# A change to a kernel

A Trainium2 kernel in raw Bass. Each change is traced through the code before it is run; then its result is given, and at the end why.

## The inputs

From the reference program:

~~~python
kernel_name = 'mk_xattn_ffn_d2_seqx_r4_4a14dd'
~~~

The reference program's inputs, by name, type and shape:

~~~text
x: float32 [8, 256, 512]
ctx_1024: float32 [8, 256, 256]
mask_BxS2_bf1: bool [8, 256]
L0_xattn_Wq: float32 [512, 2048]
L0_xattn_Wk: float32 [256, 2048]
L0_xattn_Wv: float32 [256, 2048]
L0_xattn_Wo: float32 [2048, 512]
L0_xattn_gq: float32 [128]
L0_xattn_gk: float32 [128]
L0_ffn_gate_w: float32 [2048, 512]
L0_ffn_gate_b: float32 [2048]
L0_ffn_val_w: float32 [2048, 512]
L0_ffn_val_b: float32 [2048]
L0_ffn_out_w: float32 [512, 2048]
L0_ffn_out_b: float32 [512]
L1_xattn_Wq: float32 [512, 2048]
L1_xattn_Wk: float32 [256, 1024]
L1_xattn_Wv: float32 [256, 1024]
L1_xattn_Wo: float32 [2048, 512]
L1_ffn_lut: float32 [16]
L1_ffn_gate_idx: int32 [1376, 512]
L1_ffn_up_idx: int32 [1376, 512]
L1_ffn_down_idx: int32 [512, 1376]
~~~

## The kernel

This version passes the check below. Parts that the changes do not touch are left out, as marked.

~~~python
from contextlib import ExitStack
import concourse.bass as bass
from concourse import mybir
F32, F16, BF16 = mybir.dt.float32, mybir.dt.float16, mybir.dt.bfloat16
I32, U8 = mybir.dt.int32, mybir.dt.uint8
ALU = mybir.AluOpType
ACT = mybir.ActivationFunctionType
AX = mybir.AxisListType.X
RMAX = bass.bass_isa.ReduceOp.max
RADD = bass.bass_isa.ReduceOp.add
ds = bass.ds
P = 128
T, D = 2048, 512
B, S = 8, 256
C = 256
# ... lines 16 to 18 left out
NT, KD, KC, ST = T // P, D // P, C // P, S // P
# ... lines 20 to 26 left out
HI, LO = 0, 1
ROUND = 12582912.0
MASKED = 1e30
X_UP = 2.0 ** 10
# ... lines 31 to 33 left out
Q_DOWN = 2.0 ** -18
KV_DOWN = 2.0 ** -21
# ... lines 36 to 41 left out
    def sb(self, name, shape, dt=F32):
        return self.enter_context(self.nc.sbuf_tensor(f"{self.stage}_{name}", shape, dt))
# ... lines 44 to 55 left out
def power_scales(dve, link, scale, inverse, greatest):
    bits = scale.bitcast(I32)
# ... lines 58 to 69 left out
def settle(eng, passed):
    eng.sem_inc(passed, 1)
def load_inputs(nc, io, g):
    with Scope(nc, "load") as s:
# ... lines 74 to 80 left out
        s_scale = s.sem("scale")
# ... lines 82 to 91 left out
        def _(act):
# ... lines 93 to 95 left out
            for k in range(KC):
                nc.scalar.activation(g.cT[:, HI, k, :], ctx32[:, k, :], ACT.Copy,
                                     scale=g.ctx_scale[:, 0:1]).then_inc(s_hi, 1)
# ... lines 99 to 132 left out
def normalize_all(nc, g, xT, stage):
    with Scope(nc, stage) as s:
# ... lines 135 to 138 left out
        bank = [s.ps(f"bank{n}", [P, KD, P]) for n in range(2)]
        s_stats, s_aggr, s_var, s_rstd = s.sem("stats"), s.sem("aggr"), s.sem("var"), s.sem("rstd")
        s_passed = s.sem("passed")
# ... lines 142 to 144 left out
        def columns(half, t):
            return xT[:, half, :, ds(t * P, P)]
# ... lines 147 to 153 left out
        def _(dve):
# ... lines 155 to 163 left out
            def center(t, n, free=None):
                if free is not None:
                    dve.wait_ge(s_turned, free)
                nc.vector.tensor_scalar(xn[:, n, :], g.x[:, ds(t, 1), :].rearrange("p a d -> p (a d)"),
                                        mean_var[:, ds(t, 1), 0], rstd[:, ds(t, 1)],
# ... lines 169 to 182 left out
        def _(pe):
            def turn(t, n, free=None):
                pe.wait_ge(s_xn, t + 1)
                if free is not None:
                    pe.wait_ge(s_lo, free)
                for k in range(KD):
                    mm = nc.tensor.transpose(bank[n][:, k, :], xn[:, n, k * P:(k + 1) * P], g.ident32[:, :])
                mm.then_inc(s_turned, 1)
            turn(0, 0)
            turn(1, 1)
            with pe.Fori(1, NT // 2) as i:
                for n in range(2):
                    turn(2 * i + n, n, 2 * i + n - 1)
        @block.scalar
        def _(act):
            with act.Fori(0, NT // 2) as i:
                for n in range(2):
                    act.wait_ge(s_turned, 2 * i + n + 1)
                    settle(act, s_passed)
                    nc.scalar.activation(columns(HI, 2 * i + n), bank[n][:, :, :], ACT.Copy,
                                         scale=X_UP).then_inc(s_hi, 1)
def attention(nc, io, g, layer):
    rms = layer == 0
    KV = HG if rms else HG // 2
    WK = KV * P
    NI = NG * B
    pieces = [KD, KC * WK // 512, KC * WK // 512, HG]
    starts = [sum(pieces[:n]) for n in range(5)]
    NP = starts[4]
    LOOK, PER_LOOK, PER_SPLIT = (4, 3, 4) if rms else (5, 2, 5)
    AHEAD = 1 if rms else 2
    with Scope(nc, f"l{layer}x") as top:
        xT = top.sb("xT", [P, 2, KD, T], F16)
        W = top.sb("W", [P, 2, 2, NP * 512], F16)
# ... lines 217 to 226 left out
        if rms:
            natural = s.sb("natural", [P, 4, HG, P])
            square = s.sb("square", [P, 2, HG, P])
            sums = s.sb("sums", [P, 4, HG])
            variance = s.sb("variance", [P, 4, HG])
            root = s.sb("root", [P, 4, HG])
            rnorm = s.sb("rnorm", [P, 4, HG])
        else:
# ... lines 235 to 241 stand in the diff
        negmax = s.sb("negmax", [P, HG, ST])
        bias = s.sb("bias", [P, HG, ST])
        rowsum = s.sb("rowsum", [P, HG, ST])
        recip = s.sb("recip", [P, HG, ST])
        recip2 = s.sb("recip2", [P, HG, ST])
        proj_ps = [s.ps(f"proj{n}", [P, 512]) for n in range(2)]
        turn_ps = [s.ps(f"turn{n}", [P, 512]) for n in range(2)]
        score_ps = [s.ps(f"score{n}", [P, ST, S]) for n in range(2)]
        out_ps = [s.ps(f"out{n}", [P, 512]) for n in range(2)]
        s_passed = s.sem("passed")
# ... lines 252 to 254 left out
        s_turned, s_qk_hi, s_qk_lo, s_v_hi, s_v_lo = (s.sem(n) for n in ("turned", "qk_hi", "qk_lo", "v_hi", "v_lo"))
        s_score, s_masked, s_max, s_bias, s_exp, s_recip, s_recip2, s_norm = (
            s.sem(n) for n in ("score", "masked", "max", "bias", "exp", "recip", "recip2", "norm"))
        s_pt, s_pt_hi, s_pt_lo, s_att, s_att_hi, s_att_lo, s_y, s_x = (
# ... lines 259 to 261 left out
        PREP = 4 + 4 + 4 + (9 if rms else 6)
        def w_piece(par, part, n, a=0, b=512):
            return W[:, ds(par, 1), part, n * 512 + a:n * 512 + b].rearrange("p a c -> p (a c)")
        def w_q(par, part, k, a=0, b=512):
            return w_piece(par, part, starts[0] + k, a, b)
        def w_kv(par, part, which, k, a=0, b=WK):
# ... lines 268 to 274 stand in the diff
            m = n - 2
            if m < 0:
                m, a = m + NPROJ, a - 1
            if rms:
                if m < 4:
# ... lines 280 to 282 left out
            elif m < 3:
                pe.wait_ge(s_qk_lo, 3 * a + m + 1)
            else:
                pe.wait_ge(s_v_lo, a + 1)
        def xt(part, k, b, tt=None):
            if tt is None:
                return xT[:, part, k, ds(b * S, S)]
            return xT[:, part, k, ds(b * S + tt * P, P)]
        def ct(part, k, b, tt=None):
            if tt is None:
                return g.cT[:, part, k, ds(b * S, S)]
            return g.cT[:, part, k, ds(b * S + tt * P, P)]
        def pe_project(pe, a, b, par, n):
            free_proj(pe, a, n)
            out = proj_ps[n % 2]
            if rms:
                tt = n % 2
                if n < 2:
                    mm = exact_product(pe, out[:, :], lambda p, k: xt(p, k, b, tt), lambda p, k: w_q(par, p, k), KD)
# ... lines 302 to 313 stand in the diff
                                       lambda p, k: ct(p, k, b), KC)
            else:
                for tt in range(ST):
                    mm = exact_product(pe, out[:, tt * WK:(tt + 1) * WK], lambda p, k: ct(p, k, b, tt),
                                       lambda p, k: w_kv(par, p, 2, k), KC)
            mm.then_inc(s_proj, 1)
        def pe_turn_qk(pe, a, n):
            pe.wait_ge(s_natural, 4 * a + (2 if n < 2 else 4))
            if n < 2:
                pe.wait_ge(s_pt_lo, 4 * a - 2 + n)
            else:
                pe.wait_ge(s_qk_lo, 4 * a + n - 1)
            for h in range(2):
                for tt in range(ST):
                    mm = nc.tensor.transpose(turn_ps[n % 2][:, h * S + tt * P:h * S + (tt + 1) * P],
                                             natural[:, 2 * (n // 2) + tt, 2 * (n % 2) + h, :], g.ident32[:, :])
# ... lines 330 to 337 stand in the diff
                                   lambda p, k: qT[:, buf(qT, i), p, h, tt * P:(tt + 1) * P].rearrange("p a c -> p (a c)"),
                                   lambda p, k: kT[:, buf(kT, i), p, h * KV // HG, :].rearrange("p a c -> p (a c)"), 1)
            mm.then_inc(s_score, 1)
        def pe_turn_probs(pe, i, h):
            pe.wait_ge(s_norm, 4 * i + h + 1)
            if rms:
                if h < 2:
                    pe.wait_ge(s_qk_lo, 4 * i + 3 + h)
                else:
                    pe.wait_ge(s_pt_lo, 4 * i + h - 1)
            else:
                pe.wait_ge(s_pt_lo, 4 * i + h - 1)
            for kt in range(ST):
                for qt in range(ST):
# ... lines 352 to 354 left out
        def pe_values(pe, i, pair):
            if pair == 0:
                pe.wait_ge(s_v_lo, (2 if rms else 1) * (i + 1))
            pe.wait_ge(s_x, 2 * i - 1 + pair)
            def product(heads, out, value, prob):
                for ready, parts in ((s_pt_hi, ((HI, HI), (LO, HI))), (s_pt_lo, ((HI, LO),))):
                    pe.wait_ge(ready, 4 * i + heads)
                    mm = exact_product(pe, out, value, prob, ST, ready is s_pt_hi, ready is s_pt_lo, parts)
                return mm
            if rms:
# ... lines 365 to 371 stand in the diff
                             lambda p, k: probsT[:, p, pair, k, :, :].rearrange("p h q -> p (h q)"))
            mm.then_inc(s_att, 1)
        def pe_output(pe, i, tt, par, pairs=(0, 1)):
            def product(pair, first, last, parts):
                return exact_product(pe, out_ps[tt][:, :],
                                     lambda p, k: oT[:, p, 2 * pair + k, tt * P:(tt + 1) * P],
                                     lambda p, k: w_piece(par, p, starts[3] + 2 * pair + k), 2, first, last, parts)
            if 0 in pairs:
                pe.wait_ge(s_att_lo, 2 * i + tt + 1)
                product(0, True, False, ((HI, HI), (HI, LO), (LO, HI)))
            if 1 in pairs:
                pe.wait_ge(s_att_hi, 2 * i + 2)
                product(1, False, False, ((HI, HI), (HI, LO)))
                pe.wait_ge(s_att_lo, 2 * i + 2)
                product(1, False, True, ((LO, HI),)).then_inc(s_y, 1)
        def pe_body(pe, i, parB, bA, parA, new_weights=None):
            a = i + 1
# ... lines 389 to 423 stand in the diff
                pe_scores(pe, i, 2)
                A(0)
                pe_turn_probs(pe, i, 1)
                pe_scores(pe, i, 3)
                A(1)
# ... lines 429 to 439 stand in the diff
                pe_output(pe, i, 1, parB)
        def act_exp(act, i, h, parB):
            act.wait_ge(s_bias, 4 * i + h + 1)
            act.wait_ge(s_pt, 4 * i + h - 1)
            if not rms:
                settle(act, s_passed)
            for qt in range(ST):
                src = score_ps[h % 2][:, qt, :] if rms else masked[:, h % 2, qt, :]
                ins = nc.scalar.activation(probs[:, h % 2, qt, :], src, ACT.Exp, bias=bias[:, h, qt:qt + 1],
                                           scale=g.coef0[:, 0:1] if rms else factor[:, ds(parB, 1), 4],
                                           accum_out=rowsum[:, h, qt:qt + 1])
            ins.then_inc(s_exp, 1)
        def act_square(act, a, n):
            act.wait_ge(s_proj, 6 * a + n + 1)
            act.wait_ge(s_sum, 4 * a + n - 1)
            nc.scalar.activation(square[:, n % 2, :, :].rearrange("p h c -> p (h c)"), proj_ps[n % 2][:, :],
                                 ACT.Square).then_inc(s_square, 1)
        def probsT_of(part, h):
            return probsT[:, part, h // 2, :, h % 2, :]
        def act_probsT(act, i, h):
            act.wait_ge(s_pt, 4 * i + h + 1)
            act.wait_ge(s_att, 2 * i - 1 + h // 2)
            nc.scalar.activation(probsT_of(HI, h), turn_ps[h % 2][:, :].rearrange("p (k q) -> p k q", k=ST),
                                 ACT.Copy).then_inc(s_pt_hi, 1)
        def act_attention(act, i, pair):
            act.wait_ge(s_att, 2 * i + pair + 1)
# ... lines 466 to 474 stand in the diff
                act.wait_ge(s_turned, 4 * a + n + 1)
                act.wait_ge(s_score, 4 * a)
                nc.scalar.activation(qk_part(a, HI, n), turn_ps[n % 2][:, :], ACT.Copy,
                                     scale=1.0 if n < 2 else g.gain[:, 0:1]).then_inc(s_qk_hi, 1)
            else:
                act.wait_ge(s_proj, 4 * a + n + 1)
                if not isinstance(a, int):
# ... lines 482 to 501 stand in the diff
            act.wait_ge(s_prep, PREP * (group + 1))
            if not isinstance(group, int):
                act.wait_ge(s_y, 2 * B * (group - 1) + 2)
            settle(act, s_passed)
            nc.scalar.activation(W[:, ds(par, 1), HI, ds(n * 512, 512)].rearrange("p a c -> p (a c)"),
                                 stage[:, ds(n * 512, 512)], ACT.Copy,
# ... lines 508 to 544 stand in the diff
                if A:
                    act_qk(act, a, 0)
                act_probsT(act, i, 1)
                act_exp(act, i, 3, parB)
                if A:
                    act_qk(act, a, 1)
                    act_qk(act, a, 2)
                act_probsT(act, i, 2)
                act_attention(act, i, 0)
                act_probsT(act, i, 3)
                if A:
                    act_exp(act, a, 0, parA)
                    act_v(act, a, 0)
                act_attention(act, i, 1)
                if A:
                    act_exp(act, a, 1, parA)
                if extra:
                    extra()
        def dve_bias(dve, i, h, b, parB):
            dve.wait_ge(s_score, 4 * i + h + 1)
            if rms:
                nc.vector.tensor_reduce(negmax[:, h, :], score_ps[h % 2][:, :, :], AX, ALU.max,
                                        negate=True).then_inc(s_max, 1)
            else:
                dve.wait_ge(s_exp, 4 * i + h - 1)
                nc.vector.tensor_tensor(masked[:, h % 2, :, :], score_ps[h % 2][:, :, :],
                                        g.mask_add[:, ds(b * S, S)].unsqueeze(1).broadcast_to([P, ST, S]),
                                        ALU.add).then_inc(s_masked, 1)
                dve.wait_ge(s_masked, 4 * i + h + 1)
                nc.vector.tensor_reduce(negmax[:, h, :], masked[:, h % 2, :, :], AX, ALU.max,
                                        negate=True).then_inc(s_max, 1)
            dve.wait_ge(s_max, 4 * i + h + 1)
            dve.wait_ge(s_exp, 4 * i + h - 3)
            nc.vector.tensor_scalar(bias[:, h, :], negmax[:, h, :],
                                    g.coef0[:, 0:1] if rms else factor[:, ds(parB, 1), 4],
                                    None, ALU.mult).then_inc(s_bias, 1)
        def dve_recip(dve, i, h, b):
            dve.wait_ge(s_exp, 4 * i + h + 1)
            dve.wait_ge(s_norm, 4 * i + h - 3)
            if rms:
                nc.vector.reciprocal(recip[:, h, :], rowsum[:, h, :]).then_inc(s_recip, 1)
            else:
                nc.vector.reciprocal(recip2[:, h, :], rowsum[:, h, :]).then_inc(s_recip2, 1)
                dve.wait_ge(s_recip2, 4 * i + h + 1)
                nc.vector.tensor_scalar(recip[:, h, :], recip2[:, h, :], g.any_valid[:, ds(b, 1)], None,
                                        ALU.mult).then_inc(s_recip, 1)
        def dve_sum(dve, a, n, par):
            dve.wait_ge(s_square, 4 * a + n + 1)
            nc.vector.tensor_reduce(sums[:, n, :], square[:, n % 2, :, :], AX, ALU.add).then_inc(s_sum, 1)
            dve.wait_ge(s_sum, 4 * a + n + 1)
            nc.vector.tensor_scalar(variance[:, n, :], sums[:, n, :], factor[:, ds(par, 1), n // 2], EPS,
                                    ALU.mult, ALU.add).then_inc(s_var, 1)
        def dve_natural(dve, a, n, par):
            dve.wait_ge(s_root, 4 * a + n + 1)
            nc.vector.tensor_scalar(rnorm[:, n, :], root[:, n, :], factor[:, ds(par, 1), 2 + n // 2], None,
                                    ALU.mult).then_inc(s_rnorm, 1)
            dve.wait_ge(s_rnorm, 4 * a + n + 1)
            dve.wait_ge(s_turned, 4 * a - 2 + 2 * (n // 2))
            nc.vector.tensor_tensor(natural[:, n, :, :], proj_ps[n % 2][:, :].rearrange("p (h c) -> p h c", h=HG),
                                    rnorm[:, n, :].unsqueeze(2).broadcast_to([P, HG, P]),
                                    ALU.mult).then_inc(s_natural, 1)
        def dve_probsT(dve, i, h):
            dve.wait_ge(s_pt_hi, 4 * i + h + 1)
            nc.vector.tensor_tensor(probsT_of(LO, h), turn_ps[h % 2][:, :].rearrange("p (k q) -> p k q", k=ST),
                                    probsT_of(HI, h), ALU.subtract).then_inc(s_pt_lo, 1)
        def dve_attention(dve, i, pair):
            dve.wait_ge(s_att_hi, 2 * i + pair + 1)
            hp = slice(2 * pair, 2 * pair + 2)
            nc.vector.scalar_tensor_tensor(out=oT[:, LO, hp, :].rearrange("p h q -> p (h q)"), in0=out_ps[pair][:, :],
                                           scalar=ATT_DOWN, in1=oT[:, HI, hp, :].rearrange("p h q -> p (h q)"),
                                           op0=ALU.mult, op1=ALU.subtract).then_inc(s_att_lo, 1)
        def dve_qk(dve, a, n):
            dve.wait_ge(s_qk_hi, QKL * a + n + 1)
            src = turn_ps[n % 2] if rms else proj_ps[n % 2]
# ... lines 619 to 625 stand in the diff
            dve.wait_ge(s_v_hi, NV * a + n + 1)
            nc.vector.scalar_tensor_tensor(out=v_part(a, LO, n), in0=proj_ps[(NPROJ - NV + n) % 2][:, :],
                                           scalar=KV_DOWN, in1=v_part(a, HI, n),
                                           op0=ALU.mult, op1=ALU.subtract).then_inc(s_v_lo, 1)
        def dve_output(dve, i, tt, b, par):
            dve.wait_ge(s_y, 2 * i + tt + 1)
            dve.wait_ge(s_x, 2 * i)
            xt_ = g.x[:, ds(2 * b + tt, 1), :].rearrange("p a d -> p (a d)")
            nc.vector.scalar_tensor_tensor(out=xt_, in0=out_ps[tt][:, :], scalar=factor[:, ds(par, 1), 5],
                                           in1=xt_, op0=ALU.mult, op1=ALU.add).then_inc(s_x, 1)
        def look(dve, group, n):
            dve.wait_ge(s_stage, 64 * (group + 1))
            nc.vector.tensor_reduce(tops[:, ds(n, 1)], stage[:, ds(n * 512, 512)], AX, ALU.max,
                                    apply_absolute_value=True).then_inc(s_look, 1)
        def prepare_scales(dve, group, par):
# ... lines 641 to 653 left out
            def f(n):
                return factor[:, ds(par, 1), n]
            ctx_inv = g.ctx_inv[:, 0:1]
            link(nc.vector.tensor_scalar(f(5), inv4[:, 2:3], ctx_inv, 1.0 / KV_DOWN, ALU.mult, ALU.mult))
            link(nc.vector.tensor_scalar(f(5), f(5), inv4[:, 3:4], None, ALU.mult))
            if rms:
# ... lines 660 to 666 left out
            else:
                link(nc.vector.tensor_scalar(f(6), inv4[:, 0:1], inv4[:, 1:2], None, ALU.mult))
                link(nc.vector.tensor_scalar(f(7), f(6), ctx_inv, 1.0 / KV_DOWN, ALU.mult, ALU.mult))
                link(nc.vector.tensor_scalar(f(4), f(7), 1.0 / Q_DOWN / X_UP / float(P) ** 0.5, None, ALU.mult))
                link(nc.vector.tensor_scalar(f(6), f(6), 1.0, None, ALU.mult))
            settle(dve, s_passed)
        def split_lo(dve, group, par, n, done):
            dve.wait_ge(s_whi, done)
            nc.vector.scalar_tensor_tensor(out=W[:, ds(par, 1), LO, ds(n * 512, 512)].rearrange("p a c -> p (a c)"),
                                           in0=stage[:, ds(n * 512, 512)], scalar=piece_scale[:, ds(n, 1)],
                                           in1=W[:, ds(par, 1), HI, ds(n * 512, 512)].rearrange("p a c -> p (a c)"),
                                           op0=ALU.mult, op1=ALU.subtract).then_inc(s_wlo, 1)
        def dve_body(dve, i, b, parB, bA, parA, extra=None):
            a = i + 1
            A = bA is not None
# ... lines 682 to 732 stand in the diff
                dve_recip(dve, i, 3, b)
                if A:
                    dve_qk(dve, a, 2)
                dve_probsT(dve, i, 2)
                dve_attention(dve, i, 0)
                if A:
                    dve_bias(dve, a, 0, bA, parA)
                dve_probsT(dve, i, 3)
                if A:
                    dve_bias(dve, a, 1, bA, parA)
                    dve_recip(dve, a, 0, bA)
                    dve_v(dve, a, 0)
                dve_attention(dve, i, 1)
                if A:
                    dve_recip(dve, a, 1, bA)
                if extra:
                    extra()
                dve_output(dve, i, 0, b, parB)
                dve_output(dve, i, 1, b, parB)
        def pool_norm(pool, i, h):
            pool.wait_ge(s_recip, 4 * i + h + 1)
            settle(pool, s_passed)
            for qt in range(ST):
# ... lines 756 to 758 left out
        def pool_root(pool, a, n):
            pool.wait_ge(s_var, 4 * a + n + 1)
            nc.gpsimd.tensor_tensor(root[:, n, :], variance[:, n, :], g.minus_half[:, 0:HG],
                                    ALU.pow).then_inc(s_root, 1)
        def pool_body(pool, i, A):
# ... lines 764 to 776 stand in the diff
        def pool_tops(pool, group):
            pool.wait_ge(s_look, NP * (group + 1))
            settle(pool, s_passed)
            nc.gpsimd.partition_all_reduce(all_tops[:, :], tops[:, :], P, RMAX).then_inc(s_tops, 1)
        primed = {"pe": ((s_proj, NPROJ), (s_turned, 4), (s_score, 4), (s_pt, 4), (s_att, 2), (s_y, 2)),
                  "act": ((s_square, 4), (s_pt_hi, 4), (s_qk_hi, QKL), (s_v_hi, NV), (s_exp, 4), (s_att_hi, 2)),
                  "dve": ((s_sum, 4), (s_var, 4), (s_rnorm, 4), (s_natural, 4), (s_qk_lo, QKL), (s_v_lo, NV),
                          (s_pt_lo, 4), (s_att_lo, 2), (s_x, 2), (s_masked, 4), (s_max, 4), (s_bias, 4),
# ... lines 785 to 802 left out
        def _(sp):
            def load(group):
                wq, wk, wv, wo = io["wq"][layer], io["wk"][layer], io["wv"][layer], io["wo"][layer]
                for m, (w, width) in enumerate(((wq, HG * P), (wk, WK), (wv, WK))):
                    rows = KD if m == 0 else KC
                    sp.dma_start(stage[:, starts[m] * 512:starts[m + 1] * 512].rearrange("p (k c) -> p k c", k=rows),
                                 w.rearrange("(k p) n -> p k n", p=P)[:, :, ds(group * width, width)]).then_inc(s_stage, 16)
                sp.dma_start(stage[:, starts[3] * 512:].rearrange("p (k c) -> p k c", k=HG),
                             wo.rearrange("(h p) n -> p h n", p=P)[:, ds(group * HG, HG), :]).then_inc(s_stage, 16)
# ... lines 812 to 817 left out
        def _(pe):
# ... lines 819 to 822 left out
            if rms:
                for n in range(4):
                    pe_turn_qk(pe, 1, n)
            pe_scores(pe, 1, 0)
            pe_scores(pe, 1, 1)
            def body(i, b, parB, bA, parA, _, hg=None):
                pe_body(pe, i, parB, bA, parA, None if hg is None else (hg + 2) * NP)
            groups(pe, body)
        @block.scalar
        def _(act):
# ... lines 833 to 835 left out
            if rms:
                for n in range(4):
                    act_square(act, 1, n)
                act_v(act, 1, 0)
                act_v(act, 1, 1)
            for n in range(QKL):
                act_qk(act, 1, n)
            if not rms:
                act_v(act, 1, 0)
            act_exp(act, 1, 0, 0)
            act_exp(act, 1, 1, 0)
            def body(i, b, parB, bA, parA, extra, hg=None):
                act_body(act, i, parB, bA is not None, parA, extra)
# ... lines 849 to 853 left out
        def _(dve):
# ... lines 855 to 860 left out
            if rms:
                for n in range(4):
                    dve_sum(dve, 1, n, 0)
                    dve_natural(dve, 1, n, 0)
                dve_v(dve, 1, 0)
                dve_v(dve, 1, 1)
            for n in range(QKL):
                dve_qk(dve, 1, n)
            if not rms:
                dve_v(dve, 1, 0)
            for h in range(2):
                dve_bias(dve, 1, h, 0, 0)
            for h in range(2):
                dve_recip(dve, 1, h, 0)
            def body(i, b, parB, bA, parA, extra, hg=None):
                dve_body(dve, i, b, parB, bA, parA, extra)
# ... lines 877 to 886 left out
        def _(pool):
            prime(pool, "pool")
            pool_tops(pool, 0)
            if rms:
                for n in range(4):
                    pool_root(pool, 1, n)
            pool_norm(pool, 1, 0)
            pool_norm(pool, 1, 1)
            def body(i, b, parB, bA, parA, _, hg=None):
                pool_body(pool, i, bA is not None)
            groups(pool, body, prepare=lambda group: pool_tops(pool, group))
def ffn0(nc, io, g):
    MATS = ("gate_wT", "val_wT", "out_wT")
    with Scope(nc, "f0") as s:
        w = s.sb("w", [P, 3, KD * F0], BF16)
        gamma = s.sb("gamma", [P, 4])
        with Scope(nc, "f0w") as q:
            raw = q.sb("raw", [P, 3, KD * F0])
            part = q.sb("part", [P, 3, 4])
# ... lines 906 to 909 left out
            s_part, s_part1, s_sum, s_dve, s_below, s_w = (
                q.sem(n) for n in ("part", "part1", "sum", "dve", "below", "w"))
# ... lines 912 to 926 left out
            def _(dve):
                link = Chain(dve, s_dve)
                def measure(m):
                    for k in range(4):
                        dve.wait_ge(s_load[4 * m + k], 16)
                        nc.vector.tensor_reduce(part[:, m, k:k + 1], raw[:, m, k * F0:(k + 1) * F0], AX, ALU.add,
                                                apply_absolute_value=True).then_inc(s_part, 1)
                    dve.wait_ge(s_part, 4 * m + 4)
                    nc.vector.tensor_reduce(part1[:, m:m + 1], part[:, m, :], AX, ALU.add).then_inc(s_part1, 1)
# ... lines 936 to 980 left out
        turn_ps = [s.ps(f"turn{n}", [P, 8, P], BF16) for n in range(2)]
# ... lines 982 to 987 left out
        s_passed = s.sem("passed")
# ... lines 989 to 996 left out
        def x_tile(t):
            return g.x[:, ds(t - 1, 1), :].rearrange("p a d -> p (a d)")
# ... lines 999 to 1007 left out
        def _(dve):
# ... lines 1009 to 1011 left out
            def input_side(t, done):
                nc.vector.bn_stats(stats[:, :], x_tile(t)).then_inc(s_stats, 1)
                dve.wait_ge(s_stats, t + 1)
                settle(dve, s_passed)
# ... lines 1016 to 1024 left out
                for n in range(2):
                    nc.vector.tensor_scalar(small[:, ds(4 + 2 * (t % 2) + n, 1)] if not isinstance(t, int) else
# ... lines 1027 to 1032 left out
            def fac(t, n):
                return small[:, ds(4 + 2 * (t % 2) + n, 1)]
# ... lines 1035 to 1103 left out
        def _(pool):
            def root(t):
                pool.wait_ge(s_aggr, t + 1)
                settle(pool, s_passed)
# ... lines 1108 to 1125 left out
        def _(act):
            prime(act, "act")
            act.wait_ge(s_magic, 1)
            def xturn(t):
                act.wait_ge(s_xt, t + 1)
                if not isinstance(t, int):
                    act.wait_ge(s_val, 4 * t - 4)
                settle(act, s_passed)
                nc.scalar.activation(xqT[:, ds(t % 2, 1), :, :].rearrange("p a k t -> p (a k t)"),
# ... lines 1135 to 1140 left out
            def rounded(t):
                act.wait_ge(s_hs, t + 1)
                for c in range(4):
                    act.wait_ge(s_hq, 4 * t - 3 + c)
                    nc.scalar.activation(hi_[:, c * 512:(c + 1) * 512], hid[:, c * 512:(c + 1) * 512], ACT.Identity,
                                         bias=magic[:, 0:1], scale=small[:, 10:11]).then_inc(s_hi, 1)
# ... lines 1147 to 1161 left out
        def _(pe):
# ... lines 1163 to 1168 left out
            def up(t):
                pe.wait_ge(s_xqT, t + 1)
                for c in range(4):
                    for m, (bank, ready, free) in enumerate(((gate_ps, s_gate, s_pre), (val_ps, s_val, s_v))):
                        pe.wait_ge(free, 4 * t + c - 1)
                        for k in range(KD):
                            mm = nc.tensor.matmul(bank[c % 2][:, :],
                                                  xqT[:, ds(t % 2, 1), k, :].rearrange("p a t -> p (a t)"),
# ... lines 1177 to 1203 left out
def ffn1(nc, io, g):
    NBLK = T // 512
    with Scope(nc, "f1") as s:
        gu = s.sb("gu", [P, 2, 2 * KD, F1P], F16)
        dn = s.sb("dn", [P, 2, NF, D], F16)
        xT = s.sb("xT", [P, 2, KD, T], F16)
# ... lines 1210 to 1213 left out
        with Scope(nc, "f1w") as q:
            lut = q.sb("lut", [P, LUT])
            lut_hi16 = q.sb("lut_hi16", [P, LUT], F16)
            lut_parts = q.sb("lut_parts", [P, 2, LUT])
            diag = q.sb("diag", [P, 2, LUT, P], F16)
            lut_top = q.sb("lut_top", [P, 1])
            idx = q.sb("idx", [P, 4, CW], I32)
            idx16 = q.sb("idx16", [P, 2, 4, CW], F16)
            hot = q.sb("hot", [P, RING, CW], F16)
            own_hot = q.sb("own_hot", [P, 2, CW], F16)
# ... lines 1224 to 1228 left out
            s_whi, s_alo, s_ahi, s_zero, s_passed = (q.sem(n) for n in ("whi", "alo", "ahi", "zero", "passed"))
# ... lines 1230 to 1232 left out
            def rows_of(r, j):
                return F1 - (NF - 1) * P if isinstance(r, int) and r == LAST and j == rest - 1 else P
            def cols_of(gate_up):
                return CW if gate_up else D
            def target(r, gate_up, part, j):
                if gate_up:
                    return gu[:, part, ds(2 * r + j // 2, 1), (j % 2) * CW:(j % 2 + 1) * CW].rearrange(
                        "p a (h c) -> p (a h) c", h=2)
                return dn[0:rows_of(r, j), part, 4 * (r - GU_ROUNDS) + j, :].rearrange("p (h c) -> p h c", h=2)
            def each_round(eng, body):
                with eng.Fori(0, GU_ROUNDS // 2) as pair:
                    for n in range(2):
                        body(pair * 2 + n, n, True)
# ... lines 1246 to 1248 left out
            def _(sp):
                def load(r, gate_up):
                    for j in (3, 0, 1, 2):
                        if gate_up:
                            src = io["gu_idxT"][ds((2 * r + j // 2) * P, P), (j % 2) * CW:(j % 2 + 1) * CW]
# ... lines 1254 to 1258 left out
                        if not (isinstance(r, int) and r == 0):
                            sp.wait_ge(s_i16, 4 * (r - 1) + (j + 1) % 4 + 1)
                            settle(sp, s_passed)
# ... lines 1262 to 1274 left out
            def _(act):
                act.sem_inc(s_whi, 4)
                act.sem_inc(s_ahi, 2)
                def convert(r, parity, gate_up):
                    cols = cols_of(gate_up)
                    for j in (3, 0, 1, 2):
                        if isinstance(r, int) and r == LAST and j == 3:
# ... lines 1282 to 1309 left out
                for e in range(LUT):
                    nc.scalar.activation(diag[:, LO, e, :], g.ident32[:, :], ACT.Copy,
                                         scale=lut_parts[:, LO, e:e + 1]).then_inc(s_diag, 1)
# ... lines 1313 to 1426 left out
        def _(pe):
            def block_of(i, first=False):
                for f in range(NF):
                    for m, (bank, ready, free) in enumerate(((gate_ps, s_gate, s_silu), (up_ps, s_up, s_hid))):
                        if not (first and f < 2):
                            pe.wait_ge(free, NF * i + f - 1)
                        exact_product(pe, bank[f % 2][:, :], lambda p, k: gu[:, p, m * KD + k, f * P:(f + 1) * P],
                                      lambda p, k: xT[:, p, k, ds(i * 512, 512)], KD).then_inc(ready, 1)
# ... lines 1435 to 1447 left out
        def _(act):
            def block_of(i, first=False):
                for f in range(NF):
# ... lines 1451 to 1453 left out
                    nc.scalar.activation(silu[:, f % 2, :], gate_ps[f % 2][:, :], ACT.Silu,
                                         scale=fac[:, 2:3]).then_inc(s_silu, 1)
# ... lines 1456 to 1487 left out
        def _(sp):
            out = io["out"].rearrange("(t p) d -> p t d", p=P)
            with sp.Fori(0, NT) as t:
                sp.wait_ge(s_x, t + 1)
                sp.dma_start(out[:, ds(t, 1), :], g.x[:, ds(t, 1), :]).then_inc(s_store, 16)
# ... lines 1493 to 1544 left out
~~~

## The check

Each version is built for the chip and then run in the instruction-level simulator with its race detector on. The run must end, and the outputs must be finite and agree with the reference within bounds. A version can fail by a data race, a semaphore race, a deadlock, NaN or inf, wrong values, a read of memory that it has not written, or a refusal by the build. The simulator fills memory that was never written with NaN and refuses most reads of bytes that still belong to an earlier tile.

## Change 1, to the kernel above

~~~diff
--- before.py
+++ after.py
@@ -235,7 +235,7 @@
             masked = s.sb("masked", [P, 2, ST, S])
         qT = s.sb("qT", [P, AHEAD, 2, HG, S], F16)
         kT = s.sb("kT", [P, AHEAD, 2, KV, S], F16)
-        v = s.sb("v", [P, AHEAD, 2, ST, WK], F16)
+        v = s.sb("v", [P, 2, 2, ST, WK], F16)
         probs = s.sb("probs", [P, 2, ST, S])
         probsT = s.sb("probsT", [P, 2, 2, ST, 2, S], F16)
         oT = s.sb("oT", [P, 2, HG, S], F16)
@@ -268,7 +268,7 @@
             base = starts[which] * 512 + k * WK
             return W[:, ds(par, 1), part, base + a:base + b].rearrange("p a c -> p (a c)")
         def buf(t, par):
-            return ds(par % 2, 1) if AHEAD == 2 else ds(0, 1)
+            return ds(par % 2, 1) if AHEAD == 2 or t is v else ds(0, 1)
         NPROJ = 6 if rms else 4
         NQK = 4
         def free_proj(pe, a, n):
@@ -302,12 +302,12 @@
                 else:
                     mm = exact_product(pe, out[:, :], lambda p, k: ct(p, k, b, tt),
                                        lambda p, k: w_kv(par, p, n // 2, k), KC)
-            elif n < 2:
+            elif n in (0, 2):
                 for h in range(2):
-                    c = (2 * n + h) * P
+                    c = (n + h) * P
                     mm = exact_product(pe, out[:, h * S:(h + 1) * S], lambda p, k: w_q(par, p, k, c, c + P),
                                        lambda p, k: xt(p, k, b), KD)
-            elif n == 2:
+            elif n == 1:
                 for h in range(KV):
                     mm = exact_product(pe, out[:, h * S:(h + 1) * S],
                                        lambda p, k: w_kv(par, p, 1, k, h * P, (h + 1) * P),
@@ -330,8 +330,8 @@
             mm.then_inc(s_turned, 1)
         QKL = NQK if rms else 3
         def pe_scores(pe, i, h):
-            if h == 0:
-                pe.wait_ge(s_qk_lo, QKL * i + QKL)
+            if h % 2 == 0:
+                pe.wait_ge(s_qk_lo, QKL * i + QKL - 1 + h // 2)
             pe.wait_ge(s_exp if rms else s_masked, 4 * i + h - 1)
             for tt in range(ST):
                 mm = exact_product(pe, score_ps[h % 2][:, tt, :],
@@ -365,7 +365,7 @@
                 for h in range(2):
                     c = (2 * pair + h) * P
                     mm = product(2 * pair + h + 1, out_ps[pair][:, h * S:(h + 1) * S],
-                                 lambda p, k: v[:, 0, p, k, c:c + P], lambda p, k: probsT[:, p, pair, k, h, :])
+                                 lambda p, k: v[:, buf(v, i), p, k, c:c + P].rearrange("p a c -> p (a c)"), lambda p, k: probsT[:, p, pair, k, h, :])
             else:
                 mm = product(2 * pair + 2, out_ps[pair][:, :],
                              lambda p, k: v[:, buf(v, i), p, k, pair * P:(pair + 1) * P].rearrange("p a c -> p (a c)"),
@@ -389,35 +389,37 @@
             def A(n):
                 if bA is not None:
                     pe_project(pe, a, bA, parA, n)
-            def next_scores():
-                if bA is not None:
-                    pe_scores(pe, a, 0)
-                    pe_scores(pe, a, 1)
             if new_weights is not None:
                 pe.wait_ge(s_wlo, new_weights)
+            def turn(n):
+                if bA is not None:
+                    pe_turn_qk(pe, a, n)
+            def score(h):
+                if bA is not None:
+                    pe_scores(pe, a, h)
             if rms:
                 A(0)
+                A(1)
                 pe_turn_probs(pe, i, 0)
                 pe_scores(pe, i, 2)
-                A(1)
                 pe_turn_probs(pe, i, 1)
                 pe_scores(pe, i, 3)
                 A(2)
+                pe_values(pe, i, 0)
+                A(3)
                 pe_turn_probs(pe, i, 2)
-                A(3)
-                pe_values(pe, i, 0)
+                pe_output(pe, i, 0, parB, (0,))
+                A(4)
                 pe_turn_probs(pe, i, 3)
-                A(4)
+                turn(0)
+                A(5)
                 pe_values(pe, i, 1)
-                if bA is not None:
-                    pe_turn_qk(pe, a, 0)
-                    pe_turn_qk(pe, a, 1)
-                A(5)
-                if bA is not None:
-                    pe_turn_qk(pe, a, 2)
-                    pe_turn_qk(pe, a, 3)
-                pe_output(pe, i, 0, parB)
-                next_scores()
+                turn(1)
+                turn(2)
+                pe_output(pe, i, 0, parB, (1,))
+                turn(3)
+                score(0)
+                score(1)
                 pe_output(pe, i, 1, parB)
             else:
                 pe_turn_probs(pe, i, 0)
@@ -429,11 +431,9 @@
                 A(2)
                 pe_turn_probs(pe, i, 2)
                 pe_values(pe, i, 0)
-                if bA is not None:
-                    pe_scores(pe, a, 0)
+                score(0)
                 pe_turn_probs(pe, i, 3)
-                if bA is not None:
-                    pe_scores(pe, a, 1)
+                score(1)
                 A(3)
                 pe_values(pe, i, 1)
                 pe_output(pe, i, 0, parB)
@@ -466,9 +466,11 @@
             act.wait_ge(s_y, 2 * i)
             nc.scalar.activation(oT[:, HI, 2 * pair:2 * pair + 2, :].rearrange("p h q -> p (h q)"),
                                  out_ps[pair][:, :], ACT.Copy, scale=ATT_DOWN).then_inc(s_att_hi, 1)
+        def is_q(n):
+            return n < 2 if rms else n != 1
         def qk_part(a, part, n):
-            t = qT if n < 2 else kT
-            h = 2 * (n % 2)
+            t = qT if is_q(n) else kT
+            h = 2 * (n % 2) if rms else n if is_q(n) else 0
             return t[:, buf(t, a), part, h:h + 2, :].rearrange("p a h q -> p (a h q)")
         def act_qk(act, a, n):
             if rms:
@@ -482,20 +484,17 @@
                     act.wait_ge(s_score, 4 * a - 4)
                 settle(act, s_passed)
                 nc.scalar.activation(qk_part(a, HI, n), proj_ps[n % 2][:, :], ACT.Copy,
-                                     scale=Q_DOWN if n < 2 else KV_DOWN).then_inc(s_qk_hi, 1)
+                                     scale=Q_DOWN if is_q(n) else KV_DOWN).then_inc(s_qk_hi, 1)
         def v_part(a, part, n):
             if rms:
-                return v[:, 0, part, n, :]
+                return v[:, buf(v, a), part, n, :].rearrange("p a c -> p (a c)")
             return v[:, buf(v, a), part, :, :].rearrange("p a t c -> p (a t c)")
         NV = 2 if rms else 1
         def act_v(act, a, n):
             act.wait_ge(s_proj, NPROJ * a + NPROJ - NV + n + 1)
-            if rms:
-                act.wait_ge(s_att, 2 * a)
-            elif not isinstance(a, int):
+            if not isinstance(a, int):
                 act.wait_ge(s_att, 2 * a - 2)
-            if not rms:
-                settle(act, s_passed)
+            settle(act, s_passed)
             nc.scalar.activation(v_part(a, HI, n), proj_ps[(NPROJ - NV + n) % 2][:, :], ACT.Copy,
                                  scale=KV_DOWN).then_inc(s_v_hi, 1)
         def split_hi(act, group, par, n):
@@ -508,37 +507,35 @@
                                  scale=piece_scale[:, ds(n, 1)]).then_inc(s_whi, 1)
         def act_body(act, i, parB, A, parA, extra=None):
             a = i + 1
-            def next_exps():
-                if A:
+            if rms:
+                if A:
+                    act_square(act, a, 0)
+                    act_square(act, a, 1)
+                act_probsT(act, i, 0)
+                act_probsT(act, i, 1)
+                act_exp(act, i, 2, parB)
+                if A:
+                    act_square(act, a, 2)
+                act_attention(act, i, 0)
+                if A:
+                    act_square(act, a, 3)
+                act_probsT(act, i, 2)
+                act_exp(act, i, 3, parB)
+                if A:
+                    act_v(act, a, 0)
+                act_probsT(act, i, 3)
+                if A:
+                    act_qk(act, a, 0)
+                    act_v(act, a, 1)
+                act_attention(act, i, 1)
+                if A:
+                    act_qk(act, a, 1)
+                    act_qk(act, a, 2)
+                    act_qk(act, a, 3)
                     act_exp(act, a, 0, parA)
                     act_exp(act, a, 1, parA)
-            if rms:
-                if A:
-                    act_square(act, a, 0)
-                act_probsT(act, i, 0)
-                act_exp(act, i, 2, parB)
-                if A:
-                    act_square(act, a, 1)
-                act_probsT(act, i, 1)
-                act_exp(act, i, 3, parB)
-                if A:
-                    act_square(act, a, 2)
-                act_probsT(act, i, 2)
-                if A:
-                    act_square(act, a, 3)
-                act_attention(act, i, 0)
-                act_probsT(act, i, 3)
-                act_attention(act, i, 1)
-                if A:
-                    act_v(act, a, 0)
-                    act_qk(act, a, 0)
-                    act_qk(act, a, 1)
-                    act_v(act, a, 1)
-                    act_qk(act, a, 2)
-                    act_qk(act, a, 3)
                 if extra:
                     extra()
-                next_exps()
             else:
                 act_probsT(act, i, 0)
                 act_exp(act, i, 2, parB)
@@ -619,7 +616,7 @@
             if rms:
                 scale = 1.0 if n < 2 else g.gain[:, 0:1]
             else:
-                scale = Q_DOWN if n < 2 else KV_DOWN
+                scale = Q_DOWN if is_q(n) else KV_DOWN
             nc.vector.scalar_tensor_tensor(out=qk_part(a, LO, n), in0=src[:, :], scalar=scale, in1=qk_part(a, HI, n),
                                            op0=ALU.mult, op1=ALU.subtract).then_inc(s_qk_lo, 1)
         def dve_v(dve, a, n):
@@ -682,51 +679,51 @@
             if rms:
                 if A:
                     dve_sum(dve, a, 0, parA)
+                    dve_natural(dve, a, 0, parA)
+                    dve_sum(dve, a, 1, parA)
+                dve_bias(dve, i, 2, b, parB)
                 dve_probsT(dve, i, 0)
-                dve_bias(dve, i, 2, b, parB)
-                if A:
-                    dve_natural(dve, a, 0, parA)
+                if A:
+                    dve_natural(dve, a, 1, parA)
+                dve_probsT(dve, i, 1)
                 dve_recip(dve, i, 2, b)
                 if A:
-                    dve_sum(dve, a, 1, parA)
-                dve_probsT(dve, i, 1)
+                    dve_sum(dve, a, 2, parA)
+                dve_attention(dve, i, 0)
                 dve_bias(dve, i, 3, b, parB)
                 if A:
-                    dve_natural(dve, a, 1, parA)
-                    dve_sum(dve, a, 2, parA)
+                    dve_natural(dve, a, 2, parA)
+                    dve_sum(dve, a, 3, parA)
                 dve_recip(dve, i, 3, b)
                 dve_probsT(dve, i, 2)
                 if A:
-                    dve_natural(dve, a, 2, parA)
-                    dve_sum(dve, a, 3, parA)
-                dve_attention(dve, i, 0)
-                if A:
                     dve_natural(dve, a, 3, parA)
+                    dve_v(dve, a, 0)
                 dve_probsT(dve, i, 3)
+                if A:
+                    dve_qk(dve, a, 0)
+                    dve_v(dve, a, 1)
                 dve_attention(dve, i, 1)
                 if A:
-                    dve_v(dve, a, 0)
-                    dve_qk(dve, a, 0)
                     dve_qk(dve, a, 1)
-                    dve_v(dve, a, 1)
                     dve_qk(dve, a, 2)
                     dve_qk(dve, a, 3)
-                if extra:
-                    extra()
                 dve_output(dve, i, 0, b, parB)
                 if A:
                     dve_bias(dve, a, 0, bA, parA)
                     dve_bias(dve, a, 1, bA, parA)
                     dve_recip(dve, a, 0, bA)
                     dve_recip(dve, a, 1, bA)
+                if extra:
+                    extra()
                 dve_output(dve, i, 1, b, parB)
             else:
                 dve_bias(dve, i, 2, b, parB)
                 dve_probsT(dve, i, 0)
+                dve_bias(dve, i, 3, b, parB)
+                dve_recip(dve, i, 2, b)
                 if A:
                     dve_qk(dve, a, 0)
-                dve_recip(dve, i, 2, b)
-                dve_bias(dve, i, 3, b, parB)
                 dve_probsT(dve, i, 1)
                 if A:
                     dve_qk(dve, a, 1)
@@ -764,13 +761,12 @@
             a = i + 1
             if rms and A:
                 pool_root(pool, a, 0)
+                pool_root(pool, a, 1)
             pool_norm(pool, i, 2)
             if rms and A:
-                pool_root(pool, a, 1)
                 pool_root(pool, a, 2)
+                pool_root(pool, a, 3)
             pool_norm(pool, i, 3)
-            if rms and A:
-                pool_root(pool, a, 3)
             if A:
                 pool_norm(pool, a, 0)
                 pool_norm(pool, a, 1)
~~~

### Trace

1. The hunks, in order.
- `v` becomes `[P, 2, 2, ST, WK]`, two slots in both layers; `buf` gives `v` the slot `par % 2`.
- `pe_project`, non-rms: Q at n = 0 and 2, K at n = 1; banks `proj_ps[n % 2]`.
- `pe_scores`: the `s_qk_lo` wait is split over h = 0 and h = 2.
- `pe_values`, rms: reads `v` by slot.
- `pe_body`, rms: reordered; `pe_output` for tt 0 is split by pair on `out_ps[0]`. Non-rms: `score(h)` is a renaming.
- `is_q`, `qk_part`, `act_qk`, `dve_qk`: destination and scale follow the new n order.
- `v_part`, `act_v`: slot index; rms now waits `s_att >= 2a - 2` and settles.
- `act_body`, `dve_body`, `pool_body`: rms reordered; non-rms `dve_bias(i, 3)` moves up.

2. Counting. Priming makes iteration 0 complete. After head h of iteration i, `s_score`, `s_exp`, `s_bias`, `s_norm`, `s_pt`, `s_pt_hi` and `s_pt_lo` stand at 4i + h + 1. Layer 0 is rms. The PE prologue ends with `pe_scores(pe, 1, 0)` and `pe_scores(pe, 1, 1)`; the other prologues do exp, recip and norm for h = 0, 1 of iteration 1. The first body has i = 1, a = 2; `groups` is left out, but the prologue's iteration 1 and `a = i + 1` give that value.

3. Space. Growth is confined to layer 0: one more slot of 2 × ST × WK f16 values. With `WK = KV * P` and HG = 4 (a 512-column bank is viewed as `h=HG` by P), that is 2 × 2 × 512 × 2 = 4096 bytes per partition. The full total cannot be formed from the printed lines.

4. Operands. `v[:, buf(v, a), part, n, :].rearrange("p a c -> p (a c)")` is an f16 SBUF view of 512 elements, legal as an ACT output and a DVE operand; `pe_values` takes 128 columns of it, `c:c + P`, legal as a matmul operand. Slot a % 2 is written by `act_v` and `dve_v` for iteration a, and `pe_values` reads slot i % 2 after `s_v_lo >= 2(i + 1)`. The prologue writes slot 1 for a = 1, which body 1 reads. Reuse at a = 3 waits `s_att >= 4`, both pairs of iteration 1, so the write follows the reads.

5. PE order in rms body 1, with its waits. A(0), A(1); `pe_turn_probs(1, 0)` needs `s_norm >= 5`; `pe_scores(1, 2)` needs `s_qk_lo >= 4 + 4 - 1 + 1 = 8` and `s_exp >= 5`; `pe_turn_probs(1, 1)` needs `s_norm >= 6`; `pe_scores(1, 3)` needs `s_exp >= 6`. The prologue supplies all of these. A(2) has m = 0 in `free_proj`; its rms wait is in the lines left out, and the only shown releases of that bank are `s_square` and `s_natural`.

6. ACT order in body 1. `act_square(2, 0)` waits `s_proj >= 13` and `s_sum >= 7`; `act_square(2, 1)` waits `s_proj >= 14` and `s_sum >= 8`. Both are met. `act_probsT(1, 0)` and `(1, 1)` need `s_pt >= 5, 6` and `s_att >= 1`, met. `act_exp(1, 2)` needs `s_bias >= 7`.

7. DVE order in body 1. `dve_sum(2, 0)`, then `dve_natural(2, 0)` needs `s_root >= 9`, given by `pool_root(2, 0)` after `s_var >= 9`, and `s_turned >= 6`, where the prologue left 8. `dve_sum(2, 1)` follows. `dve_bias(1, 2)` needs `s_score >= 7`, reached in step 5. `dve_probsT(1, 0)`, `dve_natural(2, 1)`, `dve_probsT(1, 1)` and `dve_recip(1, 2)` (`s_exp >= 7`) all proceed. POOL runs both roots and `pool_norm(1, 2)`.

8. Does the middle of the body lock? PE A(2) goes, `act_square(2, 2)` and `dve_sum(2, 2)` follow. `pe_values(1, 0)` needs `s_v_lo >= 4`, `s_x >= 1`, `s_pt_lo >= 6`, all met. `act_attention(1, 0)` needs `s_att >= 3`, `s_y >= 2`. A(3) needs only the n = 1 consumers. `dve_attention(1, 0)`, `dve_bias(1, 3)`, `dve_natural(2, 2)`, `dve_sum(2, 3)` run. `dve_recip(1, 3)` needs `s_exp >= 8`; ACT reaches `act_exp(1, 3)` after `act_probsT(1, 2)`, which needs `pe_turn_probs(1, 2)`: `s_norm >= 7`, `s_pt_lo >= 5`, met. No cycle up to here.

9. `probs[:, 1]`: `act_exp(1, 3)` waits `s_pt >= 6`, the transpose of head 1, which closes the overwrite.

10. `out_ps[0]` with the split output. `pe_output(i, 0, parB, (0,))` waits `s_att_lo >= 2i + 1`, so ACT and DVE have read pair 0 out. The group stays open while `pe_values(i, 1)` writes `out_ps[1]`. The Trainium skill, PSUM — Partial Sum Buffer, states that a first matmul clears the written-bits of its own bank only, so the partial sum survives. `pe_values(1, 1)` waits `s_x >= 2`, the last reader of `out_ps[1]`.

11. `turn_ps` and the moved `turn(0)`. `pe_turn_qk(2, 0)` waits `s_natural >= 10` and `s_pt_lo >= 4a - 2 + n = 6`. A count of 6 covers heads 0 and 1 of iteration 1. Bank 0 was last written by `pe_turn_probs(1, 2)` and is read by `act_probsT(1, 2)` and `dve_probsT(1, 2)`, which brings `s_pt_lo` to 7. With a = i + 1, 4a − 2 + n is 4i + 2 + n, one short of the 4i + 3 + n that head 2 + n needs. This constant belongs to the passing code, so something else closed the gap there.

12. What closed it before. `pe_values(pe, i, 1)` stood ahead of both turns, and its last rms `product` waits `s_pt_lo >= 4i + heads` with heads = 4, which is 8 for i = 1. All four heads had been read out.

13. What stands ahead of `turn(0)` now. Since `pe_turn_probs(1, 2)` the PE has waited as follows: `s_att_lo >= 3` in `pe_output`, which `dve_attention(1, 0)` gives before `dve_probsT(1, 2)`; `s_norm >= 8` and `s_pt_lo >= 6` in `pe_turn_probs(1, 3)`; and the wait of A(4), m = 2, left out. `s_norm >= 8` follows `dve_recip(1, 3)`, which follows `act_exp(1, 3)`; it is placed before `dve_probsT(1, 2)` on DVE and so says nothing about it. The n = 2 consumers, `act_square(2, 2)` and `dve_natural(2, 2)`, also precede `dve_probsT(1, 2)`; only `dve_natural(2, 3)` comes after it. On the printed lines, the transposes of `turn(0)` write `turn_ps[0]` unordered with the DVE read in `dve_probsT(1, 2)`. The same skill page warns that two engines on one bank collide and that the reader gets wrong data.

14. Remaining places. `turn(1)` comes after `pe_values(i, 1)` and is covered by `s_pt_lo >= 8`. `act_qk(2, 0)` waits `s_score >= 8` before overwriting `qT`. `score(0)` in rms waits `s_qk_lo >= 4a + 3`, which covers n = 0 to 2, Q and K of heads 0, 1; h = 2 waits for n = 3. In non-rms, `3i + 2` covers Q heads 0, 1 and K, `3i + 3` adds Q heads 2, 3; `c = (n + h) * P` and `h = n` agree. The moved `dve_bias(i, 3)` needs `pe_scores(i, 3)`, which needs `s_norm >= 4i + 2` and `s_masked >= 4i + 2` from the previous body. In the last body, with no look-ahead, `turn(0)` is absent.

15. Weighing. No deadlock was found in the traced waits, and the space total is unknown. The unordered write to `turn_ps[0]` in step 13 is present in every rms body with look-ahead, starting with i = 1 in layer 0, ahead of any later fault. The forecast is a data race on `turn_ps[0]` between `pe_turn_qk(a, 0)` and `dve_probsT(i, 2)`.

Verdict before the run: it fails with a data race (chance of passing: 7 in 100).

### Result

The version failed with a data race.

~~~text
PsumBankConflict: PSUM bank conflict (core 0): PE WRITE(l0x_turn0) and the earlier DVE READ(l0x_turn0) both use PSUM bank 2, partitions 0-31, and nothing orders them: the earlier instruction is DVE instruction #175 and engine PE is only synchronized with DVE instructions through #174.
Prior Instruction I-3738 : DVE TensorTensor wait:S[l0x_pt_hi]>=R[DVE_tmp_3667] out=[dt.float16@l0x_probsT_set+3072:[[4096, 128], [512, 2], [1, 256]]] in=[dt.float32@l0x_turn0_set:[[512, 128], [1, 512]], dt.float16@l0x_probsT_set+1024:[[4096, 128], [512, 2], [1, 256]]] op=AluOpType.subtract  update:S[l0x_pt_lo]++1
Current Instruction I-956 :  PE Matmult wait:S[l0x_pt_lo]>=R[PE_tmp_953] out=[dt.float32@l0x_turn0_set:[[512, 128], [1, 128]]] in=[dt.float32@all_ident32_set:[[128, 128], [1, 128]], dt.float32@l0x_natural_set:[[2048, 128], [1, 128]]] start_tensor_calc=True stop_tensor_calc=True is_transpose=True tile_size=(128, 128) tile_position=(0, 0) 
~~~

## Trying a fix

Step 13 found it: PE Matmult I-956 is `turn(0)` writing `l0x_turn0`, and DVE TensorTensor I-3738, DVE instruction #175, is the `dve_probsT(i, 2)` read. The `s_pt_lo` wait must count heads 2 and 3 for n = 0 and 1: `4 * a - 1 + n`.

~~~diff
--- before.py
+++ after.py
@@ -321,5 +321,5 @@
             pe.wait_ge(s_natural, 4 * a + (2 if n < 2 else 4))
             if n < 2:
-                pe.wait_ge(s_pt_lo, 4 * a - 2 + n)
+                pe.wait_ge(s_pt_lo, 4 * a - 1 + n)
             else:
                 pe.wait_ge(s_qk_lo, 4 * a + n - 1)
~~~

The new count is 4i + 3 before `turn(0)`, which `dve_probsT(i, 2)` supplies, and 4i + 4 before `turn(1)`, already forced by `pe_values(i, 1)`. The prologue needs 3 and 4, and priming gives 4. DVE reaches head 2 without `turn(0)`, so no cycle appears. The left-out `free_proj` wait, the later `extra()` on DVE and the space total remain the risks. Chance of passing: 85 in 100.

The patched version passed the check.

The run confirms that the raised count orders `turn(0)` after the DVE read and that no fault behind it showed in the simulator; the patched version was not run on a chip. It cures the fault. It gives up the overlap of `turn(0)` with that read, which was the race; the moved `turn(0)` stays. The forecast's risk from `free_proj` rested on a left-out line. The change's other hunks passed together, and none was tested alone.

## Why change 1 failed

The rule, from the message and from the Trainium skill, PSUM — Partial Sum Buffer: two engines on one bank and quadrant must be ordered by a semaphore. Before the change, `pe_values(pe, i, 1)` stood ahead of both turns, and its last wait covered the short count. A chip could be harmed (not run): where the two accesses overlap in time, the page reports a collision error and wrong reads, and the transposes can overwrite unread probabilities.

The trace in hindsight. Steps 11 to 13 decided it, and they hold: 6 against 7, the lost cover of `pe_values(i, 1)`, and the list of remaining PE waits. Steps 5, 8 and 13 rested on the left-out rms waits of `free_proj`, step 2 on the left-out `groups`. The message settles step 13's doubt: PE is synchronized only through #174, so the wait of A(4) does not cover the read. The `natural` row of 2048 confirms HG = 4 of step 3. The build accepted the larger `v`, and the patched version ran to its end in the simulator without a deadlock. The message does not print the trip; i = 1 is likely. The trace named no second fault, and the run of the patched version showed none.

To carry over. When an instruction that overwrites a PSUM bank or another buffer moves earlier in its engine's order, recount its own wait, and the waits still ahead of it, against the count that the last reader gives. The wait may have been one short and covered by an instruction it has now overtaken.
